# A change to a kernel

A Trainium2 kernel in raw Bass. Each change is traced through the code before it is run; then its result is given, and at the end why.

## The inputs

The reference program's inputs, by name, type and shape:

~~~text
x: float32 [32, 128, 256]
ctx_1024: float32 [32, 128, 256]
L0_attn_past_kv: float32 [16, 16, 16]
L0_attn_W_qkv: float32 [256, 768]
L0_attn_gn_weight: float32 [16]
L0_attn_gn_bias: float32 [16]
L0_xattn_Wq: float32 [256, 256]
L0_xattn_Wk: float32 [256, 256]
L0_xattn_Wv: float32 [256, 256]
L0_xattn_Wo: float32 [256, 256]
L0_xattn_bo: float32 [256]
L0_ffn_router_w: float32 [8, 256]
L0_ffn_w_fc: float32 [8, 256, 1024]
L0_ffn_b_fc: float32 [8, 1024]
L0_ffn_w_proj: float32 [8, 1024, 256]
L0_ffn_b_proj: float32 [8, 256]
~~~

## The kernel

This version passes the check below. Parts that the changes do not touch are left out, as marked.

~~~python
import concourse.bass as bass
from concourse import mybir
from contextlib import ExitStack
import numpy as np
B, T, C = 32, 128, 256
N_TOK = B * T
NH, HD = 16, 16
E, H = 8, 1024
P = 128
NCH = C // P
TW = 32
NT = P // TW
PAIR = TW // HD
HPT = NCH * PAIR
HC = H // P
SLOT = 256
HALVES = SLOT // P
ROW = C + 2
CAP = N_TOK + SLOT
EPS = 1e-5
SCALE = 1.0 / float(np.sqrt(HD))
CROSS = float(NH * HD)
# ... lines 23 to 30 stand in the diff
    def __init__(self, loop, k):
        self.n = ROUND * loop + k
        self.r = k % ROUND
        self.g = loop + k // ROUND
        self.fixed = isinstance(loop, int)
    def exists(self):
        return not self.fixed or 0 <= self.n < B
class Chain:
    def __init__(self, eng, sem, base):
        self.eng, self.sem, self.base, self.k = eng, sem, base, 0
    def link(self, ins, then=None):
        ins.then_inc(self.sem, 1)
        self.k += 1
        self.eng.wait_ge(self.sem, self.base + self.k)
        if then:
            then(self.eng)
def decoder_kernel(nc, x, turned, kv_blocks, w_qkv, gn_scale, gn_shift, wq_t, wk_t, wv_t, wo_t, bo,
# ... lines 48 to 51 left out
    ds = bass.ds
    ctx = ExitStack()
    with ctx:
# ... lines 55 to 57 left out
        def ab(name, shape, dt=f32):
            return attention.enter_context(nc.sbuf_tensor(name, shape, dt))
        def sem(name):
            return ctx.enter_context(nc.semaphore(name))
        sent = nc.dram_tensor("sent_rows", [E, CAP, ROW], f32, kind="Internal").ap()
        sent_flat = sent.rearrange("e r c -> (e r) c")
        total = nc.dram_tensor("residual_sum", [N_TOK + SLOT, C], f32, kind="Internal").ap()
        small = sb("small", [P, 2 * P + 32])
        bits = sb("bits", [P, BITS], bf16)
# ... lines 67 to 73 left out
        tab_i = sb("tab_i", [1, 4, E], i32)
        WROW = NCH * H + HC * C
        w_raw = sb("w_raw", [P, WROW])
        w_hi0 = sb("w_hi0", [P, WROW], f32r)
        w_lo0 = sb("w_lo0", [P, WROW], f32r)
# ... lines 79 to 85 stand in the diff
        half_neg = small[:, 2 * P + 25:2 * P + 29]
        own_head = [small[:, 2 * P + 29 + j:2 * P + 30 + j] for j in range(PAIR)]
        pad_row = small_c[:, 2 * P + 32:2 * P + 32 + HALVES * ROW].rearrange("p (h c) -> p h c", h=HALVES)
        before_b, ones_b = bits[:, 0:P], bits[:, P:2 * P]
        rows_t = [bits[:, (2 + b) * P:(3 + b) * P] for b in range(NT)]
        rows_s = [bits[:, (6 + b) * P:(7 + b) * P] for b in range(NT)]
        above, below = bits[:, 10 * P:10 * P + TW], bits[:, 10 * P + TW:10 * P + 2 * TW]
        wqk_s = ab("wqk_s", [P, NCH, 2 * C])
        wvr_s = ab("wvr_s", [P, NCH, C])
        wva_s = ab("wva_s", [P, NCH, C])
        wq_s = ab("wq_s", [P, NCH, C])
        wk_s = ab("wk_s", [P, NCH, C])
        wo_s = ab("wo_s", [P, NCH, C])
        bo_s = ab("bo_s", [P, C])
        rt_s = ab("rt_s", [P, NCH, E])
        kvb = ab("kvb", [P, NCH, P])
        gnw = ab("gnw", [P, C])
        gnb = ab("gnb", [P, C])
# ... lines 104 to 113 left out
        bits_f = staging[:, 0:BITS]
        kvb_raw = staging[:, 3 * 512:3 * 512 + C].rearrange("p (k n) -> p k n", k=NCH)
# ... lines 116 to 130 left out
        x1 = ab("x1", [P, C])
        x1_bo = [ab(f"x1_bo{i}", [P, C]) for i in range(4)]
# ... lines 133 to 140 stand in the diff
        attT = ab("attT", [P, NCH, T])
        l2st = ab("l2st", [P, 6])
# ... lines 143 to 145 left out
        x2T = ab("x2T", [P, NCH, T])
# ... lines 147 to 169 left out
        xs_hi = sb("xs_hi", [P, NCH, SLOT], f32r)
        xs_lo = sb("xs_lo", [P, NCH, SLOT], f32r)
        y_b = sb("y_b", [P, HALVES, C])
        y_w = sb("y_w", [P, HALVES, C])
        NLAST = N_TOK // (4 * P)
# ... lines 175 to 182 left out
        ps_s, (ps_prep, ps_y, bank_g, ps_f) = bank[0:NT], bank[NT:8]
        ps_g = bank_g[:, 0:C]
# ... lines 185 to 195 stand in the diff
            tab_chain counts_ready tab_ready raw_split raw_hi w_ready chain_first
            rows_turned rows_in xs_chain xs_ready fc_done h_done h_chain h_split
            y_done y_chain y_biased y_weighted meta_ready last_chain last_var last_rstd_raw last_rstd last_act last_dve out_stored
            passed""".split()
        s = {k: sem(k) for k in names}
        s_load = [sem(f"loaded{i}") for i in range(4)]
        s_turned = [sem(f"turned_loaded{i}") for i in range(4)]
        s_sent = [sem(f"sent{i}") for i in range(4)]
        s_total = [sem(f"total_stored{i}") for i in range(4)]
        s_pad = sem("pad_filled")
        s_wraw = sem("weights_loaded")
# ... lines 207 to 213 stand in the diff
            with eng.Fori(0, E // 2 - 1) as pair:
                for k in range(2):
# ... lines 216 to 218 left out
        def first(c, k):
            return c.fixed and c.n < k
# ... lines 221 to 228 stand in the diff
                for k in range(ROUND):
                    step(loop, k)
            for k in range(B - ROUND, B + DRAIN):
                step(0, k)
        def own_columns(v):
            head = v[:, 0, 0:HD]
            return bass.AP(head.tensor, head.offset,
# ... lines 236 to 247 stand in the diff
            def load(c):
                if not first(c, 4):
                    sp.wait_ge(s["xb_done"], c.n - 3)
                    apart(sp)
                    sp.wait_ge(s["prep_v"], c.n - 3)
                    apart(sp)
                sp.dma_start(xcT[c.r][:, :, :, :].rearrange("p a k t -> p (a k t)"),
                             turned[ds(c.n, 1), :, :].rearrange("b p n -> (b p) n")).then_inc(s_turned[c.r], 16)
                sp.dma_start(x_t[c.r][:, :], x[ds(c.n, 1), :, :].rearrange("b t c -> (b t) c"))\
                    .then_inc(s_load[c.r], 16)
            def store_total(c):
                sp.wait_ge(s["x2_done"], c.n + 1)
                apart(sp)
# ... lines 261 to 283 stand in the diff
                             w_fc[ds(e, 1), :, :].rearrange("e (k p) n -> p (e k) n", p=P))\
                    .then_inc(s_wraw, 16)
                sp.dma_start(w_raw[:, NCH * H:WROW].rearrange("p (k n) -> p k n", k=HC),
                             w_proj[ds(e, 1), :, :].rearrange("e (k p) n -> p (e k) n", p=P))\
                    .then_inc(s_wraw, 16)
            def step(loop, k):
# ... lines 290 to 292 left out
                if isinstance(loop, int) and k == LEAD - 1:
                    sp.dma_start(bfc_s[:, :, :], b_fc).then_inc(s["consts_expert"], 16)
                    sp.dma_start(bproj_s[:, :, :].rearrange("p e c -> p (e c)"),
                                 b_proj.rearrange("e c -> (e c)").partition_broadcast(P))\
                        .then_inc(s["consts_expert"], 16)
                    load_weights(0)
                if k == SPLIT + HC // SPLITS:
# ... lines 300 to 313 stand in the diff
                    apart(sp)
                    sp.dma_start(rows[:, :, :],
                                 sent[ds(e, 1), ds(j * SLOT, SLOT), :].rearrange("e (h p) c -> p (e h) c", p=P))\
                        .then_inc(s_rows, 16)
                if has_after:
                    sp.wait_ge(s["raw_split"], e + 2)
                    apart(sp)
                    load_weights(e + 2)
            experts(sp, expert)
            n_all = sp.value_load(tab_i[0:1, 3, 0:1], min_val=E, max_val=(2 * N_TOK) // SLOT + E)
            sp.wait_ge(s["rows_turned"], n_all + EVER)
            sp.wait_ge(s["meta_ready"], n_all + EVER)
            sp.dma_start(rows[:, :, :], sent[0, 0:SLOT, :].rearrange("(h p) c -> p h c", p=P)).then_inc(s_rows, 16)
            total_v = total[0:N_TOK, :].rearrange("(b p j) c -> b p j c", p=P, j=4)
            out_v = out.rearrange("b t c -> (b t) c").rearrange("(b p j) c -> b p j c", p=P, j=4)
            n_add = sp.value_load(tab_i[0:1, 3, 1:2], min_val=E, max_val=16 * ((2 * N_TOK) // SLOT + E))
            for half in range(HALVES):
                sp.wait_ge(s_added[half], n_add + 16 * EVER)
                apart(sp)
# ... lines 333 to 340 left out
        def _(pe):
            mm, tr = nc.tensor.matmul, nc.tensor.transpose
            def tile(r):
# ... lines 344 to 349 stand in the diff
                                  xcT[c.r][:, 0, k, :], start=(k == 0), stop=(k == NCH - 1))
                last.then_inc(s["prep_qk"], 1)
            def prep_kx(c):
# ... lines 353 to 358 stand in the diff
                                  xcT[c.r][:, 1, k, :], start=(k == 0), stop=(k == NCH - 1))
# ... lines 360 to 365 stand in the diff
                                  start=(k == 0), stop=(k == NCH - 1))
                last.then_inc(s["prep_v"], 1)
            def ret_scores(c):
                pe.wait_ge(s["qk_out"], c.n + 1)
                for k in range(NCH):
                    at = slice(k * PAIR * T, (k + 1) * PAIR * T)
                    for r in range(NT):
                        if k == 0 and not first(c, 1):
                            if first(c, 2):
                                pe.wait_ge(s["ret_decayed"], r + 1)
                            else:
                                pe.wait_ge(s["att_maxed"], 4 * (c.n - 2) + r + 1)
# ... lines 378 to 381 left out
                            last.then_inc(s["ret_scores"], 1)
# ... lines 383 to 393 stand in the diff
                        mm(ps_y[tile(r), at], kvb[:, k, tile(r)], qkT[:, 0, k, :], start=(k == 0), stop=False)
                    for j in range(PAIR):
                        for r in range(NT):
                            h = (k * NT + r) * PAIR + j
                            p_at = slice((k * PAIR + j) * T, (k * PAIR + j + 1) * T)
                            last = mm(ps_y[tile(r), at], v_ret[:, h, :], ret_p[:, r, p_at],
                                      start=False, stop=(k == NCH - 1 and j == PAIR - 1))
                last.then_inc(s["ret_done"], 1)
            def gn_mean(c):
                pe.wait_ge(s["y_sums"], c.n + 1)
                mm(ps_y[:, C:C + 2], stat_w, y_sums[:, :], start=True, stop=True).then_inc(s["gn_mean"], 1)
            def y_back(c):
                if not first(c, 1):
# ... lines 407 to 410 left out
            def x1_turn(c):
                pe.wait_ge(s["x1_done"], c.n + 1)
                for k in range(NCH):
                    last = tr(ps_g[:, k * P:(k + 1) * P], x1[:, k * P:(k + 1) * P], ident)
# ... lines 415 to 420 stand in the diff
                                  start=(k == 0), stop=(k == NCH - 1))
                last.then_inc(s["qx"], 1)
            def columns(r, b):
# ... lines 424 to 429 stand in the diff
                        for r in range(NT):
                            if k == 0 and j == 0:
                                if first(c, 1):
                                    pe.wait_ge(s["ret_decayed"], 4 + r + 1)
                                else:
                                    pe.wait_ge(s["att_exp"], 4 * (c.n - 1) + r + 1)
                            mm(ps_s[r][:, at], qx_own[c.r % 2][tile(r), k, j, :], kxT[c.r][tile(r), k, :],
                               start=(k == 0 and j == 0), stop=False)
                for b in range(NT):
                    for r in range(NT):
                        last = mm(columns(r, b), rows_t[b][tile(r), :],
                                  above[tile(r), :].unsqueeze(1).to_broadcast([TW, HPT, TW]),
                                  start=False, stop=(b == NT - 1))
# ... lines 443 to 449 stand in the diff
                    pe.wait_ge(s["o_out"], c.n)
                tr(ps_y[:, 0:T], row_max[:, :, :].rearrange("p r i -> p (r i)"), ident).then_inc(s["max_T"], 1)
            def att_scores(c):
                for k in range(NCH):
                    at = slice(k * PAIR * T, (k + 1) * PAIR * T)
                    for r in range(NT):
                        if k == 0 and (not c.fixed or c.n + 2 < B):
# ... lines 457 to 460 left out
                for b in range(NT):
                    for r in range(NT):
                        mm(columns(r, b), rows_s[b][tile(r), :],
                           below[tile(r), :].unsqueeze(1).to_broadcast([TW, HPT, TW]), start=False, stop=False)
                pe.wait_ge(s["max_out"], c.n + 1)
                for r in range(NT):
                    mm(ps_s[r][:, :], ones_f[tile(r), :], max_rows[tile(r), :, :].rearrange("p i t -> p (i t)"),
                       start=False, stop=True).then_inc(s["att_scores"], 1)
            def att_values(c):
                pe.wait_ge(s["att_exp"], 4 * (c.n + 1))
# ... lines 471 to 478 left out
                last.then_inc(s["att_done"], 1)
            def o_turn(c):
                pe.wait_ge(s["o_out"], c.n + 1)
# ... lines 482 to 485 left out
                last.then_inc(s["o_turned"], 1)
# ... lines 487 to 515 left out
            def step(loop, k):
# ... lines 517 to 522 left out
                run(att_scores, At(loop, k - 2))
# ... lines 524 to 529 left out
                run(max_scores, At(loop, k - 1))
                run(prep_qk, At(loop, k + 1))
                run(att_values, At(loop, k - 2))
# ... lines 533 to 544 stand in the diff
                    for half in range(HALVES):
                        last = tr(ps_xs[:, k * SLOT + half * P:k * SLOT + (half + 1) * P],
# ... lines 547 to 551 left out
            def expert(e, par, has_next, has_after):
                n_slots = pe.value_load(tab_i[0:1, 0, ds(e, 1)], min_val=1, max_val=N_TOK // SLOT)
                before = pe.value_load(tab_i[0:1, 1, ds(e, 1)], min_val=0, max_val=(2 * N_TOK) // SLOT + E)
                pe.wait_ge(s["w_ready"], HC * (e + 1))
                apart(pe)
                whi, wlo = w_hi[par], w_lo[par]
# ... lines 558 to 590 left out
                            turn_rows(g + 1)
            experts(pe, expert)
# ... lines 593 to 598 stand in the diff
                for j in range(PAIR):
                    last = A(q_own[:, :, j, :], ps_prep[:, 0:C].rearrange("p (k t) -> p k t", k=NCH), ACT.Copy,
                             scale=own_head[j])
                last.then_inc(s["qk_out"], 1)
            def kx_out(c):
                act.wait_ge(s["prep_kx"], c.n + 1)
                A(kxT[c.r][:, :, :].rearrange("p k t -> p (k t)"), ps_prep[:, 0:C], ACT.Copy)\
                    .then_inc(s["kx_out"], 1)
            def v_out(c):
                act.wait_ge(s["prep_v"], c.n + 1)
                A(own_columns(v_ret), ps_prep[:, 0:C].rearrange("p (g j d) -> p g j d", j=PAIR, d=HD), ACT.Copy)
                A(v_att[c.r][:, :, 0:HD], ps_prep[:, C:2 * C].rearrange("p (h d) -> p h d", d=HD), ACT.Copy)\
                    .then_inc(s["v_out"], 1)
            def y_out(c):
                act.wait_ge(s["ret_done"], c.n + 1)
                A(y_raw[:, :], ps_y[:, 0:C], ACT.Copy, accum_out=y_sums[:, 0:1])
                A(y_sq[:, :], ps_y[:, 0:C], ACT.Square, accum_out=y_sums[:, 1:2]).then_inc(s["y_sums"], 1)
            def x1_T_out(c):
                act.wait_ge(s["x1_T"], c.n + 1)
                A(x1T[:, :, :].rearrange("p k t -> p (k t)"), ps_g, ACT.Copy).then_inc(s["x1_T_out"], 1)
            def qx_out(c):
                act.wait_ge(s["qx"], c.n + 1)
                for j in range(PAIR):
# ... lines 622 to 631 stand in the diff
                A(att_p[:, r, :], ps_s[r][:, :], ACT.Exp, scale=SCALE).then_inc(s["att_exp"], 1)
            def o_out(c):
                act.wait_ge(s["att_done"], c.n + 1)
                A(att_o[:, :, :].rearrange("p i t -> p (i t)"), ps_y[:, :], ACT.Copy).then_inc(s["o_out"], 1)
            def att_back_out(c):
                act.wait_ge(s["att_back"], c.n + 1)
                A(attT[:, :, :].rearrange("p k t -> p (k t)"), ps_f[:, 0:C], ACT.Copy)\
                    .then_inc(s["att_back_out"], 1)
            def x2_T_out(c):
                act.wait_ge(s["x2_T"], c.n + 1)
                A(x2T[:, :, :].rearrange("p k t -> p (k t)"), ps_f[:, 0:C], ACT.Copy).then_inc(s["x2_T_out"], 1)
            def x2_again(c):
                act.wait_ge(s["x2_done"], c.n + 1)
                A(x2_row[c.r][1][:, 0:C], x2_row[c.r][0][:, 0:C], ACT.Copy).then_inc(s["x2_again"], 1)
            def gap_exp(c):
# ... lines 647 to 649 left out
                A(gap_e[:, :], gap[:, :], ACT.Exp).then_inc(s["gap_exp"], 1)
            PIECE = WROW // HC
            def split_hi(e, par, j):
# ... lines 653 to 655 left out
                A(w_hi[par][:, at], w_raw[:, at], ACT.Copy).then_inc(s["raw_hi"], 1)
            def step(loop, k):
# ... lines 658 to 661 left out
                for r in range(2):
                    run(att_exp, At(loop, k - 2), r)
                run(y_out, At(loop, k))
                for r in range(2, NT):
                    run(att_exp, At(loop, k - 2), r)
                run(kx_out, At(loop, k + 1))
                run(x2_T_out, At(loop, k - 3))
                run(gap_exp, At(loop, k - 4))
# ... lines 670 to 688 stand in the diff
            def xs_high(g):
                act.wait_ge(s["rows_turned"], g + 1 + EVER)
                apart(act)
                A(xs_hi[:, :, :].rearrange("p k t -> p (k t)"), ps_xs[:, :], ACT.Copy).then_inc(s["xs_chain"], 1)
            xs_high(0)
            def expert(e, par, has_next, has_after):
                n_slots = act.value_load(tab_i[0:1, 0, ds(e, 1)], min_val=1, max_val=N_TOK // SLOT)
                before = act.value_load(tab_i[0:1, 1, ds(e, 1)], min_val=0, max_val=(2 * N_TOK) // SLOT + E)
                def slot(g, split):
                    for j in range(HC):
# ... lines 699 to 704 left out
                        A(h_f[j % 2][:, :], ps_h[j % 4][:, 0:SLOT], ACT.Gelu_apprx_tanh,
                          bias=bfc_s[:, ds(e, 1), j:j + 1].rearrange("p e j -> p (e j)")
                          if not isinstance(e, int) else bfc_s[:, e, j:j + 1]).then_inc(s["h_done"], 1)
                        if split:
                            split_hi(e + 1, 1 - par, j)
                    xs_high(g + 1)
                slot(before, has_next)
# ... lines 712 to 715 left out
            for b in range(NLAST):
                act.wait_ge(s["last_rstd"], b + 1)
                for j in range(1, 4):
                    A(last_out[b][:, j, :], last_in[b][:, j, :], ACT.Identity, bias=last_nm[:, b, j:j + 1],
                      scale=last_rs[:, b, j:j + 1]).then_inc(s["last_act"], 1)
        @block.vector
        def _(dve):
# ... lines 723 to 740 stand in the diff
                dve.wait_ge(s["gn_rstd"], c.n + 1)
                dve.wait_ge(s["xb_done"], c.n + 1)
                dve.wait_ge(s["y_centred"], c.n + 1)
                ch = Chain(dve, s["ln1_chain"], LN1 * c.n)
                ch.link(V.scalar_tensor_tensor(out=x1_pre[:, :], in0=y_c[:, :], scalar=grstd[:, 0:1],
                                               in1=xb[:, :], op0=ALU.mult, op1=ALU.add))
                V.bn_stats(l1st[:, :], x1_pre[:, :]).then_inc(s["ln1_chain"], 1)
            def ln1_sum(c):
                dve.wait_ge(s["ln1_chain"], LN1 * c.n + 2)
                apart(dve)
# ... lines 751 to 759 left out
            def att_norm(c):
                dve.wait_ge(s["o_turned"], c.n + 1)
# ... lines 762 to 775 left out
            def ln2_norm(c):
                dve.wait_ge(s["ln2_rstd"], c.n + 1)
                if not first(c, 4):
                    dve.wait_ge(s_sent[c.r], 32 * c.g)
                    dve.wait_ge(s_total[c.r], 16 * c.g)
                V.tensor_scalar(x2_row[c.r][0][:, 0:C], x2_pre[:, :], l2mv[:, 0:1], l2rstd[:, 0:1],
                                ALU.subtract, ALU.mult).then_inc(s["x2_done"], 1)
# ... lines 783 to 785 left out
            def pick(c):
                dve.wait_ge(s["lg_out"], c.n + 1)
# ... lines 788 to 793 stand in the diff
                ch.link(V.tensor_tensor(hot[:, :, :], lanes8.unsqueeze(1).to_broadcast([P, 2, E]),
                                        top_f[:, :].unsqueeze(2).to_broadcast([P, 2, E]), ALU.is_equal))
                V.tensor_tensor(hot_b[:, :], hot[:, 0, :], hot[:, 1, :], ALU.add).then_inc(s["picked"], 1)
            def put(c):
# ... lines 798 to 801 left out
                ch.link(V.tensor_tensor(place2[:, :, :], hot[:, :, :],
                                        place[:, :].unsqueeze(1).to_broadcast([P, 2, E]), ALU.mult))
# ... lines 804 to 807 left out
            def split_lo(e, par, j):
                at = slice(j * PIECE, (j + 1) * PIECE)
                dve.wait_ge(s["raw_hi"], HC * e + j + 1)
                last = V.tensor_tensor(w_lo[par][:, at], w_raw[:, at], w_hi[par][:, at].bitcast(f32),
                                       ALU.subtract)
# ... lines 813 to 816 left out
            def step(loop, k):
# ... lines 818 to 823 left out
                run(gn_moments, At(loop, k))
                run(gn_centre, At(loop, k))
# ... lines 826 to 833 stand in the diff
                    for j in range(SPLITS):
                        split_lo(0, 0, SPLITS * (k - SPLIT) + j)
            V.memset(v_ret[:, :, :], 0.0)
# ... lines 837 to 849 stand in the diff
            steps(dve, step)
            ch = Chain(dve, s["tab_chain"], 0)
            row = tab_f
            V.memset(row[0:1, 3, :], 1.0)
            ch.link(V.tensor_tensor(row[0:1, 2, :], filled[0:1, :], region[0:1, :], ALU.subtract))
            V.tensor_copy(tab_i[0:1, 2, :], row[0:1, 2, :]).then_inc(s["counts_ready"], 1)
            ch.link(V.tensor_scalar(row[0:1, 0, :], row[0:1, 2, :], float(SLOT - 1), None, ALU.add))
            ch.link(V.tensor_copy(tab_i[0:1, 0, :], row[0:1, 0, :]))
            ch.link(V.tensor_scalar(tab_i[0:1, 1, :], tab_i[0:1, 0, :], SLOT.bit_length() - 1, None,
                                    ALU.logical_shift_right))
            ch.link(V.tensor_copy(row[0:1, 0, :], tab_i[0:1, 1, :]))
            ch.link(V.tensor_scalar(row[0:1, 0, :], row[0:1, 0, :], 1.0, None, ALU.max))
            ch.link(V.tensor_tensor_scan(row[0:1, 1, :], row[0:1, 3, :], row[0:1, 0, :], 0.0,
                                         ALU.mult, ALU.add))
# ... lines 864 to 867 left out
            V.tensor_copy(tab_i[0:1, 3, :], row[0:1, 3, :]).then_inc(s["tab_ready"], 1)
            dve.wait_ge(s["tab_ready"], 1)
            dve.sem_inc(s["chain_first"], 1)
            dve.wait_ge(s["consts_expert"], 16 * CONSTS_EXPERT)
# ... lines 872 to 883 left out
            def expert(e, par, has_next, has_after):
                n_slots = dve.value_load(tab_i[0:1, 0, ds(e, 1)], min_val=1, max_val=N_TOK // SLOT)
                before = dve.value_load(tab_i[0:1, 1, ds(e, 1)], min_val=0, max_val=(2 * N_TOK) // SLOT + E)
                def slot(g, split):
                    for j in range(HC):
# ... lines 889 to 893 left out
                        V.tensor_tensor(h_lo[j % 4][:, :], h_f[j % 2][:, :], h_hi[j % 4][:, :].bitcast(f32),
                                        ALU.subtract).then_inc(s["h_split"], 1)
# ... lines 896 to 928 left out
            def last_norm(b):
# ... lines 930 to 933 left out
                V.tensor_scalar(last_out[b][:, 0, :], last_in[b][:, 0, :], last_mv[:, b, 0, 0:1],
                                last_rs[:, b, 0:1], ALU.subtract, ALU.mult).then_inc(s["last_dve"], 1)
# ... lines 936 to 941 left out
        def _(pool):
            G = nc.gpsimd
            def xb_(c):
# ... lines 945 to 947 left out
                G.tensor_tensor(xb[:, :], x_t[c.r][:, :], gnb[:, :], ALU.add).then_inc(s["xb_done"], 1)
# ... lines 949 to 956 left out
            def shares(c):
                row1, row2 = x2_row[c.r]
                pool.wait_ge(s["gap_exp"], c.n + 1)
# ... lines 960 to 967 left out
            def rstd(c, out_ap, var_ap, wait, done):
                pool.wait_ge(s[wait], c.n + 1)
                G.tensor_tensor(out_ap, var_ap, half_neg[:, 0:1], ALU.pow).then_inc(s[done], 1)
            def x1_bo_(c):
# ... lines 972 to 974 left out
                G.tensor_tensor(x1_bo[c.r][:, :], x1[:, :], bo_s[:, :], ALU.add).then_inc(s["x1_bo_done"], 1)
            def send(c):
                pool.wait_ge(s["placed"], c.n + 1)
                apart(pool)
                pool.wait_ge(s["x2_again"], c.n + 1)
                apart(pool)
# ... lines 981 to 983 left out
            def step(loop, k):
# ... lines 985 to 987 left out
                run(shares, At(loop, k - 4))
# ... lines 989 to 996 stand in the diff
                G.dma_start(total[N_TOK + half * P:N_TOK + (half + 1) * P, :], pad_row[:, half, 0:C])\
                    .then_inc(s_added[half], 16 * EVER)
# ... lines 999 to 1005 stand in the diff
                before = pool.value_load(tab_i[0:1, 1, ds(e, 1)], min_val=0, max_val=(2 * N_TOK) // SLOT + E)
                with pool.Fori(0, n_slots) as i:
                    g = before + i
                    for half in range(HALVES):
                        pool.wait_ge(s["y_biased"], HALVES * g + half + 1 + EVER)
                        apart(pool)
                        pool.wait_ge(s_added[half], 16 * (g + EVER))
                        apart(pool)
                        G.tensor_scalar(y_w[:, half, :], y_b[:, half, :], meta[:, half, 0:1], None, ALU.mult)\
# ... lines 1015 to 1017 left out
                        apart(pool)
# ... lines 1019 to 1026 left out
def shape_constants():
    gamma = 1.0 - 2.0 ** (-5.0 - np.arange(NH, dtype=np.float64))
    t = np.arange(T)
    diff = t[None, :] - t[:, None]
    power = np.where(diff >= 0, gamma[:, None, None] ** np.maximum(diff, 0), 0.0)
    order = [(k * NT + r) * PAIR + j for r in range(NT) for k in range(NCH) for j in range(PAIR)]
    decay = np.ascontiguousarray(power[order].transpose(1, 0, 2)).astype(np.float32).reshape(P, NT, HPT * T)
    p = np.arange(P)
    small = np.zeros((P, 2 * P + 32 + HALVES * ROW), np.float32)
    small[:, 0:P] = np.eye(P)
# ... lines 1037 to 1043 stand in the diff
    small[:, 2 * P + 25:2 * P + 29] = -0.5
    for j in range(PAIR):
        small[:, 2 * P + 29 + j] = p % TW // HD == j
    for half in range(HALVES):
        small[:, 2 * P + 32 + half * ROW + C + 1] = N_TOK + half * P + p
    bits = np.zeros((P, BITS), np.float32)
    bits[:, 0:P] = p[:, None] < p[None, :]
    bits[:, P:2 * P] = 1.0
    q = p % TW
    for b in range(NT):
        at = slice((2 + b) * P, (3 + b) * P)
        bits[:, at] = (p[None, :] == TW * b + q[:, None]) & (q[:, None] < TW - 1)
        bits[q == TW - 1, at] = p < TW * b
# ... lines 1057 to 1065 left out
def kernel(**inputs):
# ... lines 1067 to 1078 left out
    decay, small, bits = shape_constants()
# ... lines 1080 to 1099 left out
~~~

## The check

Each version is built for the chip and then run in the instruction-level simulator with its race detector on. The run must end, and the outputs must be finite and agree with the reference within bounds. A version can fail by a data race, a semaphore race, a deadlock, NaN or inf, wrong values, a read of memory that it has not written, or a refusal by the build. The simulator fills memory that was never written with NaN and refuses most reads of bytes that still belong to an earlier tile.

## Change 1, to the kernel above

~~~diff
--- before.py
+++ after.py
@@ -23,8 +23,8 @@
 NEG = -1.0e30
 LEAD = 8
 ROUND = 4
-SPLIT = B + 1
-SPLITS = 4
+SPLIT = B - 4
+SPLITS = 2
 DRAIN = 4
 BITS = 10 * P + 2 * TW
 class At:
@@ -79,7 +79,8 @@
         decay = ab("decay", [P, NT, HPT * T])
         ident, stat_w = small[:, 0:P], small[:, P:2 * P]
         eps_c, minus_one, one_c, t_c = (small[:, 2 * P + i:2 * P + i + 1] for i in range(4))
-        slot_neg = [small[:, 2 * P + 4 + i:2 * P + 5 + i] for i in range(HPT)]
+        slot_rows = [small[:, 2 * P + 4 + i:2 * P + 5 + i] for i in range(HPT)]
+        low_rows = small[:, 2 * P + 31:2 * P + 32]
         region = small[:, 2 * P + 8:2 * P + 16]
         lanes8 = small[:, 2 * P + 16:2 * P + 24]
         lane = small[:, 2 * P + 24:2 * P + 25]
@@ -133,8 +134,10 @@
         x1T = ab("x1T", [P, NCH, T])
         qx_own = [ab(f"qx_own{i}", [P, NCH, PAIR, T]) for i in range(2)]
         row_max = ab("row_max", [P, NT, TW])
-        max_rows = ab("max_rows", [P, HPT, T])
-        ones_f = ab("ones_f", [P, T])
+        max_hi = ab("max_hi", [P, T], f32r)
+        max_part = ab("max_part", [P, T])
+        max_rows = ab("max_rows", [P, HPT, T], f32r)
+        ones_f = ab("ones_f", [P, T], f32r)
         att_o = ab("att_o", [P, HPT, T])
         rden = ab("rden", [P, HPT, NT])
         att_n = ab("att_n", [P, HPT, NT, HD])
@@ -185,11 +188,11 @@
         ps_h = bank[0:4]
         ps_out = bank[4:6]
         ps_xs = bank[6]
-        names = """consts_first consts consts_expert kvb_scaled zeroed cleared_first cleared
+        names = """got_small got_wqk got_wk got_wv got_decay got_mix got_gn got_late consts_expert kvb_scaled bits_out zeroed cleared_first cleared
             prep_qk qk_out prep_v v_out prep_kx kx_out
             ret_scores ret_decayed ret_done y_sums gn_mean gn_moments gn_chain gn_rstd y_back xb_done y_centred
             ln1_chain ln1_var ln1_rstd x1_done x1_bo_done x1_T x1_T_out qx qx_out
-            max_scores att_maxed max_T max_out att_scores att_exp att_done o_out o_turned
+            max_scores att_maxed max_twice max_T max_hi_out max_split max_out att_scores att_exp att_done o_out o_turned
             rden_done att_norm att_back att_back_out att_proj
             ln2_chain ln2_var ln2_rstd x2_done x2_again x2_T x2_T_out logits lg_out
             top_chain gap_done gap_exp picked ranked rank_read put_chain placed share_chain shared
@@ -207,7 +210,7 @@
         s_rows = sem("rows_loaded")
         s_added = [sem(f"rows_added{half}") for half in range(HALVES)]
         s_last = [sem(f"last_loaded{b}") for b in range(NLAST)]
-        CONSTS_FIRST, CONSTS, CONSTS_EXPERT = 6, 8, 2
+        CONSTS_EXPERT = 2
         EVER = 1
         GN, LN1, LN2, TOP, PUT, SHARE = 3, 3, 3, 4, 4, 3
         def experts(eng, body):
@@ -221,8 +224,10 @@
         def run(stage, c, *more):
             if c.exists():
                 stage(c, *more)
-        def steps(eng, step):
+        def steps(eng, step, between=None):
             step(0, -1)
+            if between:
+                between()
             for k in range(LEAD):
                 step(0, k)
             with eng.Fori(LEAD // ROUND, B // ROUND - 1) as loop:
@@ -236,12 +241,10 @@
                            [list(head.ap[0]), [PAIR * TW, NH // PAIR], [TW + HD, PAIR], [1, HD]])
         def apart(eng):
             eng.sem_inc(s["passed"], 1)
-        def pad_rows(eng, some):
-            eng.wait_ge(s["counts_ready"], 1)
-            for e in some:
-                cnt = eng.value_load(tab_i[0:1, 2, e:e + 1], min_val=0, max_val=N_TOK)
-                eng.dma_start(sent[e, ds(cnt, SLOT), :].rearrange("(h p) c -> p h c", p=P),
-                              pad_row).then_inc(s_pad, 16)
+        def pad_rows(eng, e):
+            cnt = eng.value_load(tab_i[0:1, 2, ds(e, 1)], min_val=0, max_val=N_TOK)
+            eng.dma_start(sent[ds(e, 1), ds(cnt, SLOT), :].rearrange("e (h p) c -> p (e h) c", p=P),
+                          pad_row).then_inc(s_pad, 16)
         block = ctx.enter_context(nc.Block())
         @block.sync
         def _(sp):
@@ -261,23 +264,12 @@
                 sp.dma_start(total[ds(c.n * T, T), :], x2_row[c.r][0][:, 0:C])\
                     .then_inc(s_total[c.r], 16)
             load(At(0, 0))
-            for dst, src in ((small[:, :], small_c[:, 0:2 * P + 32]),
-                             (wqk_s[:, :, :], w_qkv[:, 0:2 * C].rearrange("(k p) n -> p k n", p=P)),
-                             (wk_s[:, :, :], wk_t.rearrange("(k p) n -> p k n", p=P)),
-                             (wvr_s[:, :, :], w_qkv[:, 2 * C:3 * C].rearrange("(k p) n -> p k n", p=P)),
-                             (wva_s[:, :, :], wv_t.rearrange("(k p) n -> p k n", p=P)),
-                             (decay[:, :, :], decay_c)):
-                sp.dma_start(dst, src).then_inc(s["consts_first"], 16)
+            sp.dma_start(wqk_s[:, :, :], w_qkv[:, 0:2 * C].rearrange("(k p) n -> p k n", p=P))\
+                .then_inc(s["got_wqk"], 16)
+            sp.dma_start(decay[:, :, :], decay_c).then_inc(s["got_decay"], 16)
             load(At(0, 1))
-            for dst, src in ((kvb_raw, kv_blocks.rearrange("k p n -> p k n")),
-                             (gnw[:, :], gn_scale.partition_broadcast(P)),
-                             (gnb[:, :], gn_shift.partition_broadcast(P)),
-                             (bits_f, bits_c),
-                             (wq_s[:, :, :], wq_t.rearrange("(k p) n -> p k n", p=P)),
-                             (wo_s[:, :, :], wo_t.rearrange("(k p) n -> p k n", p=P)),
-                             (bo_s[:, :], bo.partition_broadcast(P)),
-                             (rt_s[:, :, :], router_t.rearrange("(k p) n -> p k n", p=P))):
-                sp.dma_start(dst, src).then_inc(s["consts"], 16)
+            sp.dma_start(bits_f, bits_c).then_inc(s["got_mix"], 16)
+            sp.dma_start(wo_s[:, :, :], wo_t.rearrange("(k p) n -> p k n", p=P)).then_inc(s["got_late"], 16)
             load(At(0, 2))
             def load_weights(e):
                 sp.dma_start(w_raw[:, 0:NCH * H].rearrange("p (k n) -> p k n", k=NCH),
@@ -300,14 +292,18 @@
                     sp.wait_ge(s["raw_split"], 1)
                     load_weights(1)
             steps(sp, step)
-            pad_rows(sp, range(0, E // 2))
-            sp.wait_ge(s_pad, 16 * E)
+            sp.wait_ge(s["counts_ready"], 1)
+            pad_rows(sp, 0)
             for r in range(4):
                 sp.wait_ge(s_sent[r], 32 * (B // 4))
             sp.wait_ge(s["tab_ready"], 1)
             def expert(e, par, has_next, has_after):
                 n_slots = sp.value_load(tab_i[0:1, 0, ds(e, 1)], min_val=1, max_val=N_TOK // SLOT)
                 before = sp.value_load(tab_i[0:1, 1, ds(e, 1)], min_val=0, max_val=(2 * N_TOK) // SLOT + E)
+                if has_next:
+                    pad_rows(sp, e + 1)
+                sp.wait_ge(s_pad, 16 * (e + 1))
+                apart(sp)
                 with sp.Fori(0, n_slots) as j:
                     sp.wait_ge(s["rows_turned"], before + j + EVER)
                     sp.wait_ge(s["meta_ready"], before + j + EVER)
@@ -344,6 +340,8 @@
                 return slice(r * TW, (r + 1) * TW)
             def prep_qk(c):
                 pe.wait_ge(s["kx_out"], c.n + 1)
+                if first(c, 1):
+                    pe.wait_ge(s["got_wqk"], 16)
                 for m in range(2 * NCH):
                     for k in range(NCH):
                         last = mm(ps_prep[:, m * P:(m + 1) * P], wqk_s[:, k, m * P:(m + 1) * P],
@@ -353,6 +351,8 @@
                 pe.wait_ge(s_turned[c.r], 16 * (c.g + 1))
                 if not first(c, 1):
                     pe.wait_ge(s["v_out"], c.n)
+                if first(c, 1):
+                    pe.wait_ge(s["got_wk"], 16)
                 for m in range(NCH):
                     for k in range(NCH):
                         last = mm(ps_prep[:, m * P:(m + 1) * P], wk_s[:, k, m * P:(m + 1) * P],
@@ -360,6 +360,8 @@
                 last.then_inc(s["prep_kx"], 1)
             def prep_v(c):
                 pe.wait_ge(s["qk_out"], c.n + 1)
+                if first(c, 1):
+                    pe.wait_ge(s["got_wv"], 32)
                 for i, w in enumerate((wvr_s, wva_s)):
                     for k in range(NCH):
                         last = mm(ps_prep[:, i * C:(i + 1) * C], xcT[c.r][:, i, k, :], w[:, k, :],
@@ -383,11 +385,13 @@
             def ret_values(c):
                 pe.wait_ge(s["ret_decayed"], 4 * (c.n + 1))
                 pe.wait_ge(s["v_out"], c.n + 1)
+                if first(c, 1):
+                    pe.wait_ge(s["kvb_scaled"], 1)
                 if not first(c, 1):
                     if first(c, 2):
                         pe.wait_ge(s["gn_moments"], 1)
                     else:
-                        pe.wait_ge(s["max_out"], c.n - 1)
+                        pe.wait_ge(s["max_split"], c.n - 1)
                 for k in range(NCH):
                     at = slice(k * T, (k + 1) * T)
                     for r in range(NT):
@@ -415,6 +419,8 @@
                 last.then_inc(s["x1_T"], 1)
             def qx(c):
                 pe.wait_ge(s["x1_T_out"], c.n + 1)
+                if first(c, 1):
+                    pe.wait_ge(s["got_late"], 64)
                 for m in range(NCH):
                     for k in range(NCH):
                         last = mm(ps_g[:, m * P:(m + 1) * P], wq_s[:, k, m * P:(m + 1) * P], x1T[:, k, :],
@@ -424,6 +430,8 @@
                 return ps_s[r][:, :].rearrange("p (h s) -> p h s", s=T)[:, :, tile(b)]
             def max_scores(c):
                 pe.wait_ge(s["qx_out"], c.n + 1)
+                if first(c, 1):
+                    pe.wait_ge(s["bits_out"], 1)
                 for k in range(NCH):
                     for j in range(PAIR):
                         at = slice((k * PAIR + j) * T, (k * PAIR + j + 1) * T)
@@ -443,7 +451,7 @@
                         if b == NT - 1:
                             last.then_inc(s["max_scores"], 1)
             def max_turn(c):
-                pe.wait_ge(s["att_maxed"], 4 * (c.n + 1))
+                pe.wait_ge(s["max_twice"], c.n + 1)
                 if first(c, 1):
                     pe.wait_ge(s["gn_moments"], 2)
                 else:
@@ -533,12 +541,10 @@
                 run(logits, At(loop, k - 3))
                 run(max_turn, At(loop, k - 1))
                 run(o_turn, At(loop, k - 2))
-            pe.wait_ge(s["consts_first"], 16 * CONSTS_FIRST)
-            pe.wait_ge(s["kvb_scaled"], 1)
-            pe.wait_ge(s["consts"], 16 * CONSTS)
-            pe.wait_ge(s["zeroed"], 1)
-            pe.wait_ge(s["cleared"], 1)
-            steps(pe, step)
+            def between():
+                pe.wait_ge(s["got_small"], 16)
+                pe.wait_ge(s["cleared"], 1)
+            steps(pe, step, between)
             def turn_rows(g):
                 pe.wait_ge(s_rows, 16 * (g + 1))
                 for k in range(NCH):
@@ -593,6 +599,18 @@
         @block.scalar
         def _(act):
             A = nc.scalar.activation
+            for dst, src, done in (
+                    (small[:, :], small_c[:, 0:2 * P + 32], "got_small"),
+                    (wk_s[:, :, :], wk_t.rearrange("(k p) n -> p k n", p=P), "got_wk"),
+                    (wvr_s[:, :, :], w_qkv[:, 2 * C:3 * C].rearrange("(k p) n -> p k n", p=P), "got_wv"),
+                    (wva_s[:, :, :], wv_t.rearrange("(k p) n -> p k n", p=P), "got_wv"),
+                    (kvb_raw, kv_blocks.rearrange("k p n -> p k n"), "got_mix"),
+                    (gnw[:, :], gn_scale.partition_broadcast(P), "got_gn"),
+                    (gnb[:, :], gn_shift.partition_broadcast(P), "got_gn"),
+                    (wq_s[:, :, :], wq_t.rearrange("(k p) n -> p k n", p=P), "got_late"),
+                    (bo_s[:, :], bo.partition_broadcast(P), "got_late"),
+                    (rt_s[:, :, :], router_t.rearrange("(k p) n -> p k n", p=P), "got_late")):
+                act.dma_start(dst, src).then_inc(s[done], 16)
             def qk_out(c):
                 act.wait_ge(s["prep_qk"], c.n + 1)
                 A(qkT[:, :, :, :].rearrange("p a k t -> p (a k t)"), ps_prep[:, :], ACT.Copy)
@@ -622,10 +640,13 @@
                     last = A(qx_own[c.r % 2][:, :, j, :], ps_g.rearrange("p (k t) -> p k t", k=NCH), ACT.Copy,
                              scale=own_head[j])
                 last.then_inc(s["qx_out"], 1)
+            def max_hi_out(c):
+                act.wait_ge(s["max_T"], c.n + 1)
+                A(max_hi[:, :], ps_y[:, 0:T], ACT.Copy).then_inc(s["max_hi_out"], 1)
             def max_out(c):
-                act.wait_ge(s["max_T"], c.n + 1)
+                act.wait_ge(s["max_split"], c.n + 1)
                 for i in range(HPT):
-                    last = A(max_rows[:, i, :], ps_y[:, 0:T], ACT.Copy, scale=slot_neg[i])
+                    last = A(max_rows[:, i, :], max_part[:, :], ACT.Copy, scale=slot_rows[i])
                 last.then_inc(s["max_out"], 1)
             def att_exp(c, r):
                 act.wait_ge(s["att_scores"], 4 * c.n + r + 1)
@@ -670,19 +691,23 @@
                 run(qk_out, At(loop, k + 1))
                 run(x2_again, At(loop, k - 3))
                 run(o_out, At(loop, k - 2))
+                run(max_hi_out, At(loop, k - 1))
                 run(max_out, At(loop, k - 1))
+                if isinstance(loop, int) and k == 0:
+                    bits_out()
                 if SPLIT <= k < SPLIT + HC // SPLITS:
                     for j in range(SPLITS):
                         split_hi(0, 0, SPLITS * (k - SPLIT) + j)
-            act.wait_ge(s["consts_first"], 16 * CONSTS_FIRST)
-            act.wait_ge(s["consts"], 16 * CONSTS)
-            A(bits[:, :], bits_f, ACT.Copy)
-            A(kvb[:, :, :], kvb_raw, ACT.Copy, scale=CROSS).then_inc(s["kvb_scaled"], 1)
-            act.wait_ge(s["cleared"], 1)
-            steps(act, step)
+            def between():
+                act.wait_ge(s["got_mix"], 32)
+                A(kvb[:, :, :], kvb_raw, ACT.Copy, scale=CROSS).then_inc(s["kvb_scaled"], 1)
+                act.wait_ge(s["cleared"], 1)
+            def bits_out():
+                A(bits[:, :], bits_f, ACT.Copy).then_inc(s["bits_out"], 1)
+            act.wait_ge(s["got_small"], 16)
+            steps(act, step, between)
             act.wait_ge(s["gap_exp"], B)
             A(gelu_warm[:, :], half_neg[:, 0:1], ACT.Gelu_apprx_tanh)
-            pad_rows(act, range(E // 2, E))
             act.wait_ge(s["consts_expert"], 16 * CONSTS_EXPERT)
             act.wait_ge(s["tab_ready"], 1)
             act.sem_inc(s["h_done"], EVER)
@@ -723,18 +748,29 @@
             V = nc.vector
             def ret_decay(c, r):
                 dve.wait_ge(s["ret_scores"], 4 * c.n + r + 1)
+                if r == 0 and first(c, 1):
+                    dve.wait_ge(s["got_decay"], 16)
                 V.tensor_tensor(ret_p[:, r, :], ps_s[r][:, :], decay[:, r, :], ALU.mult)\
                     .then_inc(s["ret_decayed"], 1)
             def att_max(c, r):
                 dve.wait_ge(s["max_scores"], 4 * c.n + r + 1)
                 V.reduce_max(row_max[:, r, 0:HPT], ps_s[r][:, :].rearrange("p (h s) -> p h s", s=T), AX.X)\
                     .then_inc(s["att_maxed"], 1)
+            def max_twice(c):
+                dve.wait_ge(s["att_maxed"], 4 * (c.n + 1))
+                V.tensor_copy(row_max[:, :, HPT:2 * HPT], row_max[:, :, 0:HPT]).then_inc(s["max_twice"], 1)
+            def max_split(c):
+                dve.wait_ge(s["max_hi_out"], c.n + 1)
+                V.scalar_tensor_tensor(out=max_part[:, :], in0=max_hi[:, :].bitcast(f32), scalar=low_rows,
+                                       in1=ps_y[:, 0:T], op0=ALU.mult, op1=ALU.subtract).then_inc(s["max_split"], 1)
             def gn_moments(c):
                 dve.wait_ge(s["gn_mean"], c.n + 1)
                 V.tensor_copy(gm[:, :], ps_y[:, C:C + 2]).then_inc(s["gn_moments"], 1)
             def gn_centre(c):
                 dve.wait_ge(s["gn_moments"], c.n + 1)
                 dve.wait_ge(s["y_back"], c.n + 1)
+                if first(c, 1):
+                    dve.wait_ge(s["got_gn"], 32)
                 V.scalar_tensor_tensor(out=y_c[:, :], in0=ps_g, scalar=gm[:, 0:1], in1=gnw[:, :],
                                        op0=ALU.subtract, op1=ALU.mult).then_inc(s["y_centred"], 1)
             def ln1_stats(c):
@@ -788,6 +824,8 @@
                 apart(dve)
                 ch = Chain(dve, s["top_chain"], TOP * c.n)
                 ch.link(V.max(top[:, :], lg[:, :]), apart)
+                if not first(c, 1):
+                    dve.wait_ge(s["gap_exp"], c.n)
                 V.tensor_tensor(gap[:, :], top[:, 1:2], top[:, 0:1], ALU.subtract).then_inc(s["gap_done"], 1)
                 ch.link(V.max_index(top_i[:, :], top[:, :], lg[:, :]))
                 ch.link(V.tensor_copy(top_f[:, :], top_i[:, 0:2]))
@@ -826,8 +864,10 @@
                 run(ln1_stats, At(loop, k))
                 for r in range(NT):
                     run(att_max, At(loop, k - 1), r)
+                run(max_twice, At(loop, k - 1))
                 run(ln1_sum, At(loop, k))
                 run(lg_out, At(loop, k - 3))
+                run(max_split, At(loop, k - 1))
                 run(att_norm, At(loop, k - 2))
                 run(ln1_norm, At(loop, k))
                 if SPLIT <= k < SPLIT + HC // SPLITS:
@@ -837,13 +877,12 @@
             for i in range(4):
                 V.memset(v_att[i][:, :, HD:TW], 0.0).then_inc(s["cleared_first"], 1)
             V.memset(row_max[:, :, :], 0.0)
-            V.memset(ones_f[:, :], 1.0)
+            V.memset(ones_f[:, :].bitcast(f32), 1.0)
             for i in range(4):
                 dve.wait_ge(s["cleared_first"], 4)
                 last = V.memset(v_att[i][:, :, HD:HD + 1], 1.0)
             last.then_inc(s["cleared"], 1)
-            dve.wait_ge(s["consts_first"], 16 * CONSTS_FIRST)
-            dve.wait_ge(s["consts"], 16 * CONSTS)
+            dve.wait_ge(s["got_small"], 16)
             V.tensor_copy(filled[:, :], region)
             V.tensor_copy(tok[:, :], lane).then_inc(s["zeroed"], 1)
             dve.wait_ge(s["zeroed"], 1)
@@ -989,8 +1028,9 @@
                 run(rstd, At(loop, k), l1rstd[:, :], l1var[:, :], "ln1_var", "ln1_rstd")
                 run(x1_bo_, At(loop, k))
                 run(send, At(loop, k - 4))
-            pool.wait_ge(s["consts_first"], 16 * CONSTS_FIRST)
-            pool.wait_ge(s["consts"], 16 * CONSTS)
+            pool.wait_ge(s["got_gn"], 32)
+            pool.wait_ge(s["got_small"], 16)
+            pool.wait_ge(s["got_late"], 64)
             pool.wait_ge(s["zeroed"], 1)
             steps(pool, step)
             for half in range(HALVES):
@@ -999,7 +1039,6 @@
             for r in range(4):
                 pool.wait_ge(s_sent[r], 32 * (B // 4))
                 pool.wait_ge(s_total[r], 16 * (B // 4))
-            pool.wait_ge(s_pad, 16 * E)
             pool.wait_ge(s["tab_ready"], 1)
             def expert(e, par, has_next, has_after):
                 n_slots = pool.value_load(tab_i[0:1, 0, ds(e, 1)], min_val=1, max_val=N_TOK // SLOT)
@@ -1037,7 +1076,8 @@
     small[:, P:2 * P] = 1.0 / (T * C)
     small[:, 2 * P:2 * P + 4] = EPS, -1.0, 1.0, float(T)
     for i in range(HPT):
-        small[:, 2 * P + 4 + i] = np.where(p % TW == i, -1.0, 0.0)
+        small[:, 2 * P + 4 + i] = (p % TW == i) | (p % TW == HPT + i)
+    small[:, 2 * P + 31] = p % TW >= HPT
     small[:, 2 * P + 8:2 * P + 16] = np.arange(E) * CAP
     small[:, 2 * P + 16:2 * P + 24] = np.arange(E)
     small[:, 2 * P + 24] = p
~~~

### Trace

1. The diff, in order.
- `SPLIT = B - 4`, `SPLITS = 2`: weight split of expert 0 moves into steps 28 to 31.
- `slot_neg` becomes `slot_rows` (columns 260 to 263 of `small`); `low_rows` is new at column 287.
- `max_hi`, `max_part` are new; `max_rows`, `ones_f` become f32r.
- Semaphores: `consts_first` and `consts` give way to `got_*`; `bits_out`, `max_twice`, `max_hi_out`, `max_split` are new.
- `steps` gains `between`, after step -1.
- `pad_rows` pads one expert; all calls are on SP, in `expert`; the pool's wait on `s_pad` goes.
- Constant loads are shared between SP and ScalarE; waits move to first users.
- PE: `max_turn` waits `max_twice`; `ret_values` waits `max_split`; the `zeroed` wait goes.
- ScalarE: `max_hi_out`, a new source for `max_out`, late `bits_out`.
- DVE: `max_twice`, `max_split`, a `gap_exp` wait in `pick`, the `ones_f` memset through a bitcast.
- Host: `small` columns for the new masks.

2. Do the split steps exist? HC = 8, so `HC // SPLITS` = 4 and k = 28..31 gives pieces 0..7. The tail runs `range(28, 36)`; the lead-in has k up to 7 and the loop k up to 3, so neither splits. SP tests k == 32, in the tail, and waits `raw_split` 1 before `load_weights(1)`. `w_raw`, `w_hi0`, `w_lo0` come from `sb`, not `ab`, so they are not attention buffers. Closed.

3. Are the constant counts right? `got_late`: wo on SP; wq, bo, rt on ScalarE: 4 × 16 = 64. `got_mix`: bits_f and kvb_raw, 32. `got_wv` 32, `got_gn` 32, the others 16. Every wait is for the full total, so no partial set of increments can meet one. The issuing engines differ, but a total does not care about that.

4. Does each first reader wait? `prep_kx(0)` waits `got_wk`, `prep_qk(0)` `got_wqk`, `prep_v(0)` `got_wv`. `qk_out` reads `own_head`, after ScalarE's `got_small`. `ret_values(0)` waits `kvb_scaled`; `ret_decay(0, 0)` waits `got_decay`; `gn_centre(0)` waits `got_gn`; `qx(0)` waits `got_late`, which also precedes wo and rt on PE. The pool waits gn, small and late. `bits_out` runs at ScalarE step 0, after `between` has waited `got_mix` 32; `max_scores(0)` waits for it in PE step 1. What memory `staging` names is in lines 104 to 113, left out; whether something overwrites it between the load and `bits_out` cannot be settled from the printed lines.

5. Could `v_out(0)` write `v_ret` in step -1, before `cleared`? `prep_v(c)` waits `qk_out(c)`, and the printed ScalarE order puts `qk_out` for k+1 near the end, followed by `x2_again`, `o_out`, `max_hi_out`, `max_out`. A `v_out` for k+1 placed earlier would wait on its own later instruction. So `v_out` belongs to At(loop, k), first at k = 0, behind `act.wait_ge(s["cleared"], 1)`. For PE the dropped `zeroed` wait covers `filled` and `tok`; the `ones_f` memset stands ahead of the `cleared` memset on the DVE, whose queue the Trainium skill (PSUM page) calls strict FIFO. ScalarE relies on the same increment for the `v_ret` memset.

6. Is the max arithmetic right? `row_max` columns 4..7 copy 0..3, so after the transpose rows 32r+i and 32r+4+i both hold head i's max m. `max_part` = max_hi · low − m: −m on rows 0..3, hi − m on 4..7, 0 above, where the memset left zeros. `slot_rows[i]` keeps rows i and 4+i; f32r rounding gives −hi and hi − m, which sum to −m. `ones_f` adds all 32 rows. The sign agrees with the old −1 mask. `max_split` has one PSUM tensor input, and its SBUF operands start at partition 0. Column 287 lies inside the 288 columns and beside `own_head` at 285 and 286. Values close. The f32r operand `ones_f` is written as f32 through a bitcast; 1.0 needs no rounding, and the Trainium skill does not say whether a build check objects.

7. Bank and order of `ps_y`: at k = 2, `max_turn(1)` waits `max_twice` 2 and `o_out` 1. `max_hi_out(1)` reads, then `max_split(1)` reads behind `max_hi_out` 2. `ret_values(3)` waits `max_split` ≥ 2, exactly that read. So the two readers are serial and the next writer waits. `row_max` is rewritten by `att_max(2)` only after `max_scores(2)`, a PE matmul later than the transpose. `max_rows` is rewritten after `max_split(c)`, hence after `max_turn(c)` and the earlier `att_scores` on PE. Lines of `o_turn` that name its bank are left out.

8. A cycle? ScalarE `max_out(k-1)` waits DVE `max_split(k-1)`; that waits `max_hi_out(k-1)`, just ahead of it on ScalarE. DVE's `lg_out(k-3)` needs `logits(k-3)`, ahead of `max_turn(k-1)` on PE. `att_norm(k-2)` needs `o_turn(k-2)`, after `max_turn`, which does not need it. `pick` waits `gap_exp` ≥ c.n, issued by ScalarE for the previous batch. No printed cycle.

9. Now the padding. SP waits `counts_ready` and issues `pad_rows(sp, 0)`, adding 16 to `s_pad`. In expert 0: `if has_next: pad_rows(sp, e + 1)` issues pad 1 with the same `s_pad`, then `sp.wait_ge(s_pad, 16 * (e + 1))` asks for 16. What holds pad 1 back until pad 0 has landed? Between them stand waits on `s_sent` and `tab_ready`; neither is raised by pad 0. At the wait, up to 32 may arrive: 16 from each pad.

10. Does the SP queue order them? The Trainium skill (DMA page) says completion is not FIFO per issuing engine, and that two DMAs in flight on one semaphore let the later one's increments fill the earlier one's count. So 16 can be met by a mix while pad 0 is still writing `sent[0, cnt:cnt+256]`. The slot loop then loads `rows` from `sent[ds(e, 1), ...]`, whose last slot reaches into those rows.

11. A middle trip, e = 3: pads 0..4 issued, wait 64, possible 80. Pad 3 was issued in expert 2, with no wait on `s_pad` that counts it before pad 4. The last, e = 7: no next, wait 128 = all eight, sound. The old code waited only for the total 16 · E. Elsewhere transfers that overlap have separate semaphores (`s_load`, `s_turned`, `s_sent`, `s_total`, four each) and `s_added` is waited before each next add. `apart` only increments `passed`; it orders nothing about the pads.

12. Weighing. Constants, splitting, max arithmetic and `ps_y` order close on printed lines; `staging` and the f32r memset stay open but show no fault. The wait on `s_pad` with the next pad already issued can be met by different increments in expert 0, whatever the counts. The forecast is a semaphore race at expert 0's `sp.wait_ge(s_pad, 16 * (e + 1))`, with the unordered read of `sent` as its consequence.

Verdict before the run: it fails with a semaphore race (chance of passing: 14 in 100).

### Result

The version failed with a semaphore race.

~~~text
SemaphoreRace: SP (I-358) waits for semaphore $220 pad_filled >= 16, which can be met by SP (I-288) (incremented it to 16) and also by SP (I-354) (incremented it to 32): on hardware the wait may pass after either.
~~~

## Trying a fix

Steps 9 to 11 found this: the message's SP wait on `pad_filled` (`s_pad`) >= 16 is expert 0's, I-288 is pad 0 and I-354 is pad 1, which reaches 32. Pad `e + 1` must be issued only after the wait that counts pads 0 to e.

~~~diff
--- before.py
+++ after.py
@@ -301,8 +301,8 @@
                 n_slots = sp.value_load(tab_i[0:1, 0, ds(e, 1)], min_val=1, max_val=N_TOK // SLOT)
                 before = sp.value_load(tab_i[0:1, 1, ds(e, 1)], min_val=0, max_val=(2 * N_TOK) // SLOT + E)
+                sp.wait_ge(s_pad, 16 * (e + 1))
+                apart(sp)
                 if has_next:
                     pad_rows(sp, e + 1)
-                sp.wait_ge(s_pad, 16 * (e + 1))
-                apart(sp)
                 with sp.Fori(0, n_slots) as j:
                     sp.wait_ge(s["rows_turned"], before + j + EVER)
~~~

At each wait for 16 * (e + 1) exactly e + 1 pads have been issued, so no later increment can meet it; pad `e + 1` still overlaps expert e's slots. Its rows lie in `sent[e + 1]`, while the loop reads `sent[e]`, and the next trip waits before reading them. No count or space changes. The remaining risk is a fault in the expert phase, or a left-out reader of `sent`, that this message hid; that seems smaller than the gain. Chance of passing: 85 in 100.

The patched version passed the check.

The pass confirms that waiting before `pad_rows(sp, e + 1)` removes the reported race, and the check found no second fault; the patched version was not run on a chip. It cures the fault. Given up is the overlap of two pads in flight; pad `e + 1` can still run beside expert e's slots.

## Why change 1 failed

The deciding rule is from the Trainium skill's DMA page: completion is not FIFO per issuing engine, and two DMAs in flight on one semaphore let the later one's increments fill the earlier one's count. Before the change, SP and the pool waited for `16 * E`, which only all eight pads reach.

On a chip expert 0's wait could pass before pad 0 has landed, and the load of `rows` from `sent` could then read rows not yet filled. Pad 0 normally has much time to land, so an actual bad read is probably rare (not run), but no printed wait excludes it for expert 0's first slot.

The trace in hindsight. Steps 9 and 10 decided it. Two statements are false. Step 1 says "all calls are on SP, in `expert`"; `pad_rows(sp, 0)` stands before `expert`. Step 11 says "Elsewhere transfers that overlap have separate semaphores"; the two weight loads share `s_wraw` and four loads share `got_late`. For `got_late` the waits for the full total of 64 are what protects; the wait on `s_wraw` is in lines left out. In step 10, "whose last slot reaches into those rows" does not hold where an expert's count is a nonzero multiple of 256. Step 5 partly inferred the place of `v_out` from left-out step lines. Step 4 left `staging` open and step 6 the f32r memset. The repair touches neither, and the patched version passes, so in the check both are settled. No second fault was named.

To carry over. When one final wait for all DMAs on a semaphore is split into a wait per transfer, check at each wait whether a later transfer on that semaphore may already be issued without being ordered after the increments that the wait counts; if so, the threshold does not identify the earlier transfer.
